# A change to a kernel

A Trainium2 kernel in raw Bass. Each change is traced through the code before it is run; then its result is given, and at the end why.

## The inputs

From the reference program:

~~~python
kernel_name = 'mk_adj_preln_d4_adj_r2_3b94be'
~~~

The reference program's inputs, by name, type and shape:

~~~text
x: float32 [8, 1024, 128]
adj: int32 [1024, 1024]
L0_gnn_Ws: float32 [128, 64]
L0_gnn_Wt: float32 [128, 64]
L0_gnn_Wc: float32 [128, 128]
L1_gnn_Wq: float32 [128, 128]
L1_gnn_Wk: float32 [128, 128]
L1_gnn_Wv: float32 [128, 128]
L1_gnn_Wo: float32 [128, 128]
L1_gnn_bo: float32 [128]
L2_gnn_W: float32 [128, 128]
L2_gnn_a: float32 [256, 1]
L2_gnn_node_weights: float32 [1024]
L2_gnn_node_bias: float32 [1024]
L2_gnn_ln_gamma: float32 [128]
L2_gnn_ln_beta: float32 [128]
L3_gnn_W: float32 [128, 128]
L3_gnn_a: float32 [256, 1]
~~~

## The kernel

This version passes the check below. Parts that the changes do not touch are left out, as marked.

~~~python
from contextlib import ExitStack
import numpy as np
import concourse.bass as bass
from concourse import mybir
from concourse.alu_op_type import AluOpType as ALU
ACT = mybir.ActivationFunctionType
F32, F16, BF16, I32 = mybir.dt.float32, mybir.dt.float16, mybir.dt.bfloat16, mybir.dt.int32
P = 128
B = 8
N = 1024
D = 128
T = N // P
HALF = 512
BIG = 1.0e30
EPS = 1e-5
SPLIT = 64.0
VSCALE = 256.0
SHIFT = 1024.0
PBIAS = float(12 * np.log(2.0))
ALPHA = 0.2
def build(nc, x, adj, adj_t, w_st, w_c, w_q, w_k, w_v, w_o, b_o, w_2, a_2, nw, nb, gamma, beta, w_3, w_3t, a_3, out):
    with ExitStack() as ctx:
        x_sb = ctx.enter_context(nc.sbuf_tensor("x_sb", [P, B * T, D], F32))
        mask_a = ctx.enter_context(nc.sbuf_tensor("mask_a", [P, T, N], BF16))
        mask_t = ctx.enter_context(nc.sbuf_tensor("mask_t", [P, T, N], BF16))
        ident_f = ctx.enter_context(nc.sbuf_tensor("ident_f", [P, P], F32))
        ident_b = ctx.enter_context(nc.sbuf_tensor("ident_b", [P, P], BF16))
        ident_h = ctx.enter_context(nc.sbuf_tensor("ident_h", [P, P], F16))
        shared = dict(x_sb=x_sb, mask_a=mask_a, mask_t=mask_t, ident_f=ident_f, ident_b=ident_b, ident_h=ident_h)
        set_up(nc, x, adj, adj_t, **shared)
        score_layer(nc, Score("L0", heads=1, maps=2, work_banks=1, rot=2, pool=(3,)),
                    dict(qk=[w_st], v=w_c), **shared)
        score_layer(nc, Score("L1", heads=4, maps=4, work_banks=2, rot=4, pool=(1, 4, 7)),
                    dict(qk=[w_q, w_k], v=w_v, o=w_o, b=b_o), **shared)
        gat_layer(nc, Gat("L2", gated=True), dict(v=w_2, s=a_2, gate=nw, shift=nb, gamma=gamma, beta=beta), **shared)
        gat_layer(nc, Gat("L3", gated=False), dict(v=w_3, vt=w_3t, s=a_3), **shared)
        finish(nc, x_sb, out)
def set_up(nc, x, adj, adj_t, x_sb, mask_a, mask_t, ident_f, ident_b, ident_h):
    RING = 4
    with ExitStack() as ctx:
        ring = ctx.enter_context(nc.sbuf_tensor("adj_ring", [P, RING, N], I32))
        x_in = ctx.enter_context(nc.semaphore("x_in"))
        adj_in = [ctx.enter_context(nc.semaphore(f"adj_in{r}")) for r in range(RING)]
        masked = ctx.enter_context(nc.semaphore("masked"))
        blank = ctx.enter_context(nc.semaphore("blank"))
        block = ctx.enter_context(nc.Block())
        @block.sync
        def _(sp):
            for k in range(2 * T):
                if k >= RING:
                    sp.wait_ge(masked, k - RING + 1)
                src = (adj, adj_t)[k // T]
                nc.sync.dma_start(ring[:, k % RING], src[(k % T) * P:(k % T + 1) * P, :]).then_inc(adj_in[k % RING], 16)
        @block.scalar
        def _(act):
            for b in range(B):
                nc.scalar.dma_start(x_sb[:, b * T:(b + 1) * T], x[b].rearrange("(t p) d -> p t d", p=P)).then_inc(x_in, 16)
            act.wait_ge(x_in, 16 * B)
        @block.vector
        def _(dve):
            for k in range(2 * T):
                dve.wait_ge(adj_in[k % RING], 16 * (k // RING + 1))
                nc.vector.tensor_scalar((mask_a, mask_t)[k // T][:, k % T], ring[:, k % RING], 0.0, -BIG,
                                        ALU.is_le, ALU.mult).then_inc(masked, 1)
        @block.gpsimd
        def _(pool):
            for ident in (ident_f, ident_b, ident_h):
                nc.gpsimd.memset(ident[:], 0.0).then_inc(blank, 1)
            for k, ident in enumerate((ident_f, ident_b, ident_h)):
                pool.wait_ge(blank, k + 1)
                nc.gpsimd.affine_select(out=ident[:], in_=ident[:], compare_op=ALU.not_equal, fill=1.0,
                                        base=0, pattern=[[-1, P]], channel_multiplier=1)
class Score:
    def __init__(self, name, heads, maps, work_banks, rot, pool):
        self.name, self.heads, self.maps, self.work_banks, self.rot, self.pool = name, heads, maps, work_banks, rot, pool
        self.batches = maps // heads
        self.iters = B // self.batches
        self.steps = T * maps
        self.dh = D // heads
        self.multi = heads > 1
        self.mrow = 96 if self.multi else 64
        self.projections = 4 if self.multi else 2
        self.vw = 2 * self.dh + 1
        self.aw = self.vw if self.multi else self.dh + 1
        self.acc_per_bank = 4 if self.multi else 3
        self.acc_banks = -(-T // self.acc_per_bank)
        self.root_lag = 2 if self.multi else 1
        self.pre = list(range(-(rot + 24) if self.multi else -(rot + 14), 0))
    def norm_at(self, part, s, later=0):
        if self.multi:
            return 0 if part == "pre" and s == self.pre[0] + later else 1 if part == "body" and s == 1 + later else None
        m, t = divmod(s - later + self.rot + 14, T)
        return m if t == 0 and m >= 0 and (part != "last" or m < self.maps) else None
    def work(self, part, s):
        prologue = [("T", 0), ("T", 1)] + [("QK", k) for k in range(self.projections)] + [("V", 0), ("V", 1)]
        got = []
        if self.multi:
            if part == "pre" and s - self.pre[0] < 10:
                j = s - self.pre[0] - 2
                return [(kind, 0, k) for kind, k in prologue[j:j + 1]] if j >= 0 else []
            m, t = divmod(s + self.rot + 12, T)
            if t == 0:
                got += [("M", m - 1, 0), ("M", m - 1, 1)]
            got += [("S1", m, 2 * t), ("S1", m, 2 * t + 1)]
            got = [g for g in got if g[1] >= 0 and (part != "last" or g[1] < self.maps)]
            if part == "body" and 4 <= s < 12:
                got.append((prologue[s - 4][0], 1, prologue[s - 4][1]))
            if part != "pre":
                got = {29: [("OT", 0, 0)], 30: [("OT", 0, 1)], 31: [("WO", 0, 0), ("WO", 0, 1)]}.get(s, []) + got
            return got
        m, t = divmod(s + self.rot + 8, T)
        first, count = [(0, 1), (1, 2), (3, 1), (4, 2), (6, 1), (7, 1), (8, 0), (8, 0)][t]
        if t == 6:
            got += [("M", m, 0), ("M", m, 1)]
        for k in range(first, first + count):
            got += [("S1", m, 2 * k), ("S1", m, 2 * k + 1)]
        m, t = divmod(s + self.rot + 13, T)
        first, count = {0: (0, 2), 1: (2, 2), 3: (4, 1), 4: (5, 1)}.get(t, (0, 0))
        got += [(kind, m, k) for kind, k in prologue[first:first + count]]
        return [g for g in got if g[1] >= 0 and (part != "last" or g[1] < self.maps)]
    def uses(self, part):
        steps = self.pre if part == "pre" else range(self.steps)
        return [g for s in steps for g in self.work(part, s)]
def rsqrt_steps(pool, nc, mean_var, rvar, guess, rstd, root_s, done, var_ready, tick):
    NEWTON = 4
    WAITS = 3 + 4 * NEWTON - 1
    tmp = guess[:].bitcast(F32)
    def inverse_root(b):
        k = [b * WAITS]
        def step(instruction):
            instruction.then_inc(root_s, 1)
# ... lines 132 to 148 left out
def score_layer(nc, sc, w, x_sb, mask_a, mask_t, ident_f, ident_b, ident_h):
    NS, S, L, dh, multi = sc.maps, sc.steps, sc.name, sc.dh, sc.multi
    PLACES = 4
    EXP_SCALE = 1.0 / SPLIT ** 2 / (float(np.sqrt(dh)) if multi else 1.0)
    KH = sc.projections + 2
    N_QK = len(w["qk"])
    N_ST = 1 if multi else 2
    S1_ROWS = [96] if multi else [128, 64]
    S2_ROWS = [97] if multi else [128, 65]
    USES = {part: sc.uses(part) for part in ("pre", "body", "last")}
    N_PRE, N_BODY = len(USES["pre"]), len(USES["body"])
    assert N_BODY % sc.work_banks == 0
    with ExitStack() as ctx:
        def sb(name, shape, dt):
            return ctx.enter_context(nc.sbuf_tensor(f"{L}_{name}", shape, dt))
        def ps(name, shape, dt=F32):
            return ctx.enter_context(nc.psum_tensor(f"{L}_{name}", shape, dt))
        def sem(name):
            return ctx.enter_context(nc.semaphore(f"{L}_{name}"))
# ... lines 168 to 179 left out
        stage_lo = [sb(f"stage_lo{k}", [P, N], F16) for k in range(N_QK)]
        stage_v = sb("stage_v", [P, sc.heads, T, sc.vw], F16)
        st_q = [[sb(f"st_q{m}_{k}", [P, N], F16) for k in range(N_ST)] for m in range(NS)]
        st_k = [[sb(f"st_k{m}_{k}", [P, N], F16) for k in range(N_ST)] for m in range(NS)]
# ... lines 184 to 236 left out
        plo_pool = sem("plo_pool")
        av_done = sem("av_done")
        acc_lo = sem_multi("acc_lo")
        ep_s = sem("ep_s")
        acc_free = sem("acc_free")
        o_ready = sem_multi("o_ready")
        xb_ready = sem_multi("xb_ready")
        def map_no(i, m):
            return i * NS + m
        def batch_no(i, m):
            return i * sc.batches + m // sc.heads
        def wait_released(eng, i, kind, m, k):
            if kind == "T":
                eng.wait_ge(h_ready, 2 * (i * sc.batches + m) + k + 1)
            elif kind == "QK":
                eng.wait_ge(qk_ready, sc.projections * (i * sc.batches + m) + k + 1)
            elif kind == "V":
                eng.wait_ge(v_ready, 2 * (i * sc.batches + m) + k + 1)
            elif kind == "S1":
                eng.wait_ge(s1_done, 2 * T * map_no(i, m) + k + 1)
            elif kind == "M":
                eng.wait_ge(m_row, 2 * map_no(i, m) + k + 1)
            elif kind == "OT":
                eng.wait_ge(ot_ready, 2 * i + k + 1)
            elif kind == "WO":
                eng.wait_ge(x_done, 2 * i + k + 1)
        def use_no(part, i, n):
            return n if part == "pre" else N_PRE + i * N_BODY + n
        def bank_of(part, n):
            return (n if part == "pre" else N_PRE + n) % sc.work_banks
        def pooled(t):
            return sum(a <= t for a in sc.pool)
        def wait_low(eng, i, u):
            m, t = divmod(u, T)
            if t in sc.pool:
                eng.wait_ge(plo_pool, map_no(i, m) * pooled(T - 1) + pooled(t))
            else:
                eng.wait_ge(plo_dve, map_no(i, m) * (T - pooled(T - 1)) + t + 1 - pooled(t))
        def parts(eng, body):
            body("pre", 0, sc.pre)
            with eng.Fori(0, sc.iters - 1) as i:
                body("body", i, range(S))
            body("last", sc.iters - 1, range(S))
        def has(part, u):
            return u >= 0 and (part != "last" or u < S)
        block = ctx.enter_context(nc.Block())
        @block.sync
        def _(sp):
            for dst, src in [*zip(w_qk, w["qk"]), (w_v, w["v"])] + ([(w_o, w["o"]), (b_o, w["b"])] if multi else []):
                sp.dma_start(dst[:], src).then_inc(w_in, 16)
            sp.wait_ge(ready, 1)
            def fill_stack(i, m):
                slot, h = m % NS, m % sc.heads
                sp.wait_ge(qk_ready, sc.projections * batch_no(i, m) + sc.projections)
                if multi:
                    rows = slice(h * dh, (h + 1) * dh)
                    moves = [(st_q[slot][0], stage_hi[0], rows, 0), (st_q[slot][0], stage_hi[0], rows, dh),
                             (st_q[slot][0], stage_lo[0], rows, 2 * dh), (st_k[slot][0], stage_hi[1], rows, 0),
                             (st_k[slot][0], stage_lo[1], rows, dh), (st_k[slot][0], stage_hi[1], rows, 2 * dh)]
                else:
                    q, k = slice(0, 64), slice(64, 128)
                    moves = [(st_q[slot][0], stage_hi[0], q, 0), (st_q[slot][0], stage_lo[0], q, 64),
                             (st_k[slot][0], stage_hi[0], k, 0), (st_k[slot][0], stage_hi[0], k, 64),
                             (st_q[slot][1], stage_hi[0], q, 0), (st_k[slot][1], stage_lo[0], k, 0)]
                for dst, src, rows, at in moves:
                    sp.dma_start(dst[at:at + rows.stop - rows.start, :], src[rows, :]).then_inc(st_in[slot], 16)
            def fill_values(i, m):
                sp.wait_ge(v_ready, 2 * batch_no(i, m) + 2)
                sp.dma_start(v_sl[m % NS][:], stage_v[:, m % sc.heads]).then_inc(v_in[m % NS], 16)
            def body(part, i, steps):
                for s in steps:
                    if multi and part == "pre" and s == steps[0]:
                        for m in range(NS):
                            fill_stack(i, m)
                            fill_values(i, m)
                    elif multi and part == "body" and s in (13, 14, 21, 28):
                        m = (13, 14, 21, 28).index(s)
                        sp.wait_ge(av_done, (map_no(i, m) + 1) * T)
                        fill_stack(i, NS + m)
                        fill_values(i, NS + m)
                    elif not multi:
                        m, t = divmod(s + sc.rot + 10, T)
                        if t == 0 and m >= 0 and (part != "last" or m < NS):
                            if m >= NS:
                                sp.wait_ge(s2_full, map_no(i, m - 1) * T)
                            fill_stack(i, m)
                        m, t = divmod(s + sc.rot + 8, T)
                        if t == 0 and m >= 0 and (part != "last" or m < NS):
                            if m >= NS:
                                sp.wait_ge(av_done, map_no(i, m - 1) * T)
                            fill_values(i, m)
            parts(sp, body)
        @block.tensor
        def _(pe):
            pe.wait_ge(ready, 2)
            def take_bank(part, i, n):
                uses, back = USES[part], n - sc.work_banks
                if back >= 0:
                    wait_released(pe, i, *uses[back])
                elif part != "pre":
                    wait_released(pe, 0, *USES["pre"][N_PRE + back])
                    wait_released(pe, i - 1, *USES["body"][N_BODY + back])
                return wk[:, bank_of(part, n)]
            def work(part, i, n, kind, m, k):
                bank = take_bank(part, i, n)
                if kind == "T":
                    pe.wait_ge(ln_ready, T * (i * sc.batches + m) + 4 * k + 4)
                    for t in range(4):
                        last = pe.transpose(bank[:, t * P:(t + 1) * P], hn[:, 4 * k + t], ident_f[:])
                elif kind == "QK":
                    pe.wait_ge(h_ready, 2 * (i * sc.batches + m) + 2)
                    last = pe.matmul(bank, w_qk[k // 2][:], h_t[:, k % 2 * HALF:(k % 2 + 1) * HALF], start=True,
                                     stop=True)
                elif kind == "V":
                    for t in range(4):
                        last = pe.matmul(bank[:, t * P:(t + 1) * P], h_t[:, (4 * k + t) * P:(4 * k + t + 1) * P], w_v[:],
                                         start=(t == 0), stop=(t == 3), skip_group_check=True)
                elif kind == "S1":
                    slot, t, half = m % NS, k // 2, k % 2
                    if k == 0:
                        pe.wait_ge(st_in[slot], (i + m // NS + 1) * 6 * 16)
                    for j, r in enumerate(S1_ROWS):
                        last = pe.matmul(bank, st_q[slot][j][0:r, t * P:(t + 1) * P],
                                         st_k[slot][j][0:r, half * HALF:(half + 1) * HALF],
                                         start=(j == 0), stop=(j == N_ST - 1))
                elif kind == "M":
                    pe.wait_ge(m_col, map_no(i, m) + 1)
                    for t in range(4):
                        last = pe.matmul(bank[sc.mrow:sc.mrow + 1, t * P:(t + 1) * P],
                                         mneg[:, m % NS, 4 * k + t:4 * k + t + 1], ident_h[:], start=(t == 0),
                                         stop=(t == 3), skip_group_check=True)
                elif kind == "OT":
                    pe.wait_ge(o_ready, map_no(i, NS))
                    for t in range(4):
                        last = pe.transpose(bank[:, t * P:(t + 1) * P], o[:, 4 * k + t], ident_f[:])
                elif kind == "WO":
                    pe.wait_ge(ot_ready, 2 * i + k + 1)
                    for t in range(4):
                        last = pe.matmul(bank[:, t * P:(t + 1) * P], o_t[:, (4 * k + t) * P:(4 * k + t + 1) * P], w_o[:],
                                         start=(t == 0), stop=(t == 3), skip_group_check=True)
                last.then_inc(wk_full, 1)
            def values(part, i, u):
                m, t = divmod(u, T)
                slot = m % NS
                if t == 0:
                    pe.wait_ge(v_in[slot], (i + m // NS + 1) * 16)
                    pe.wait_ge(acc_free, map_no(i, m) + 1)
                pe.wait_ge(phi_done, i * S + u + 1)
                wait_low(pe, i, u)
                v = v_sl[slot]
                for n in range(T):
                    hi = p_hi[:, u % PLACES, n * P:(n + 1) * P]
                    lo = p_lo[:, u % PLACES, n * P:(n + 1) * P]
                    first = t == 0 and n % sc.acc_per_bank == 0
                    pe.matmul(acc_tile(n, 0, sc.aw), hi, v[:, t, 0:sc.aw], start=first, stop=False,
                              skip_group_check=True)
                    if not multi:
                        pe.matmul(acc_tile(n, 0, dh), hi, v[:, t, dh + 1:], start=False, stop=False,
                                  skip_group_check=True)
                    last = pe.matmul(acc_tile(n, 0, dh + 1), lo, v[:, t, 0:dh + 1], start=False, stop=(t == T - 1),
                                     skip_group_check=True)
                last.then_inc(av_done, 1)
            def scores(part, i, u):
                m, t = divmod(u, T)
                slot = m % NS
                if u >= 2:
                    pe.wait_ge(phi_done, i * S + u - 1)
                if t == 0:
                    pe.wait_ge(m_row, 2 * map_no(i, m) + 2)
                for half in range(2):
                    cols = slice(half * HALF, (half + 1) * HALF)
                    pe.matmul(s2[:, u % 2, cols], ident_b[:], mask_t[:, t, cols], start=True, stop=False)
                    for j, r in enumerate(S2_ROWS):
                        last = pe.matmul(s2[:, u % 2, cols], st_k[slot][j][0:r, t * P:(t + 1) * P],
                                         st_q[slot][j][0:r, cols], start=False, stop=(j == N_ST - 1))
                last.then_inc(s2_full, 1)
            def body(part, i, steps):
                n = 0
                for s in steps:
                    for kind, m, k in sc.work(part, s):
                        work(part, i, n, kind, m, k)
                        n += 1
                    if has(part, s + sc.rot):
                        values(part, i, s + sc.rot)
                    if has(part, s + sc.rot + 2):
                        scores(part, i, s + sc.rot + 2)
            parts(pe, body)
        @block.scalar
        def _(act):
            act.wait_ge(ready, 1)
            def work(part, i, n, kind, m, k):
                bank = wk[:, bank_of(part, n)]
                act.wait_ge(wk_full, use_no(part, i, n) + 1)
                b = i * sc.batches + m
                if kind == "T":
                    act.activation(h_t[:, k * HALF:(k + 1) * HALF], bank, ACT.Relu).then_inc(h_ready, 1)
                elif kind == "OT":
                    act.activation(o_t[:, k * HALF:(k + 1) * HALF], bank, ACT.Copy).then_inc(ot_ready, 1)
                elif kind == "QK":
                    if k == 0 and not (part == "pre" and m == 0):
                        for slot in (range(NS) if multi else [(m - 1) % NS]):
                            act.wait_ge(st_in[slot], (i + 1 if multi else i + (m - 1) // NS + 1) * 6 * 16)
                    act.activation(stage_hi[k // 2][:, k % 2 * HALF:(k % 2 + 1) * HALF], bank, ACT.Copy)\
                       .then_inc(hi_done, 1)
                elif kind == "V":
                    if k == 0 and not (part == "pre" and m == 0):
                        for slot in (range(NS) if multi else [(m - 1) % NS]):
                            act.wait_ge(v_in[slot], (i + 1 if multi else i + (m - 1) // NS + 1) * 16)
                    act.activation(stage_v[:, :, 4 * k:4 * k + 4, 0:dh].rearrange("p h t d -> p t h d"),
                                   bank.rearrange("p (t h d) -> p t h d", t=4, h=sc.heads), ACT.Copy)\
                       .then_inc(hi_done, 1)
            def probabilities(part, i, u):
                act.wait_ge(s2_full, i * S + u + 1)
                if u >= PLACES:
                    wait_low(act, i, u - PLACES)
                act.activation(p32[:, u % PLACES], s2[:, u % 2], ACT.Exp, bias=pbias[:], scale=EXP_SCALE)\
                   .then_inc(p32_done, 1)
                act.activation(p_hi[:, u % PLACES], s2[:, u % 2], ACT.Exp, bias=pbias[:], scale=EXP_SCALE)\
                   .then_inc(phi_done, 1)
            def low_columns(i, m):
                act.wait_ge(av_done, (map_no(i, m) + 1) * T)
                act.wait_ge(acc_free, map_no(i, m) + 1)
                for bank in range(sc.acc_banks):
                    src, tiles = acc_cols(bank, dh + 1, sc.aw)
                    act.activation(lo_sum[:, tiles], src, ACT.Copy).then_inc(acc_lo, 1)
            def body(part, i, steps):
                n = 0
                for s in steps:
                    for kind, m, k in sc.work(part, s):
                        if kind in ("T", "QK", "V", "OT"):
                            work(part, i, n, kind, m, k)
                        n += 1
                    u = s + sc.rot
                    if multi and has(part, u) and u % T == T - 1:
                        low_columns(i, u // T)
                    if has(part, u + 2):
                        probabilities(part, i, u + 2)
            parts(act, body)
        @block.vector
        def _(dve):
            dve.memset(pbias[:], PBIAS).then_inc(acc_free, 1)
            for m in range(NS):
                dve.memset(st_k[m][-1][sc.mrow:sc.mrow + 1, :], SHIFT)
            dve.memset(stage_v[:, :, :, dh], VSCALE).then_inc(ready, 1)
            dve.wait_ge(w_in, 16 * (N_QK + 1 + 2 * multi))
            for t in w_qk:
                dve.tensor_scalar(t[:], t[:], SPLIT, None, ALU.mult)
            dve.tensor_scalar(w_v[:], w_v[:], VSCALE, None, ALU.mult).then_inc(ready, 1)
            def norm_stats(i, m):
# ... lines 486 to 495 left out
            def norm_rows(i, m):
# ... lines 497 to 499 left out
                for t in range(T):
                    dve.tensor_scalar(hn[:, t], x_sb[:, b * T + t], mean_var[:, t, 0:1], rstd[:, t:t + 1],
                                      ALU.subtract, ALU.mult).then_inc(ln_ready, 1)
            def work(part, i, n, kind, m, k):
                bank = wk[:, bank_of(part, n)]
                half = slice(k % 2 * HALF, (k % 2 + 1) * HALF)
                if kind == "QK":
                    dve.wait_ge(hi_done, (i * sc.batches + m) * KH + k + 1)
                    dve.tensor_tensor(stage_lo[k // 2][:, half], bank, stage_hi[k // 2][:, half], ALU.subtract)\
                       .then_inc(qk_ready, 1)
                elif kind == "V":
                    dve.wait_ge(hi_done, (i * sc.batches + m) * KH + sc.projections + k + 1)
                    tiles = slice(4 * k, 4 * k + 4)
                    dve.tensor_tensor(stage_v[:, :, tiles, dh + 1:].rearrange("p h t d -> p t h d"),
                                      bank.rearrange("p (t h d) -> p t h d", t=4, h=sc.heads),
                                      stage_v[:, :, tiles, 0:dh].rearrange("p h t d -> p t h d"),
                                      ALU.subtract).then_inc(v_ready, 1)
                elif kind == "S1":
                    g = m % NS
                    dve.wait_ge(wk_full, use_no(part, i, n) + 1)
                    dve.sem_inc(tick_dve, 1)
                    dve.tensor_tensor_reduce(junk[:, bank_of(part, n)], bank, mask_a[:, k // 2, half], 1.0, -3.0e38, ALU.add, ALU.max,
                                             mx_half[:, g, k % 2, k // 2:k // 2 + 1]).then_inc(s1_done, 1)
                    if k == 2 * T - 1:
                        dve.wait_ge(s1_done, 2 * T * (map_no(i, m) + 1))
                        dve.tensor_tensor(mx[:, g], mx_half[:, g, 0], mx_half[:, g, 1], ALU.max).then_inc(mx_s, 1)
                        dve.wait_ge(mx_s, map_no(i, m) + 1)
                        dve.tensor_scalar(mneg[:, g], mx[:, g], -1.0 / SHIFT, None, ALU.mult).then_inc(m_col, 1)
                elif kind == "M":
                    dve.wait_ge(wk_full, use_no(part, i, n) + 1)
                    dve.tensor_copy(st_q[m % NS][-1][sc.mrow:sc.mrow + 1, half], bank[sc.mrow:sc.mrow + 1, :])\
                       .then_inc(m_row, 1)
                elif kind == "WO":
                    dve.wait_ge(wk_full, use_no(part, i, n) + 1)
                    dve.wait_ge(xb_ready, i + 1)
                    xs = x_sb[:, bass.ds(i * T + 4 * k, 4)]
                    dve.tensor_tensor(xs, xs, bank.rearrange("p (t d) -> p t d", t=4), ALU.add).then_inc(x_done, 1)
            def low_parts(i, u):
                dve.wait_ge(phi_done, i * S + u + 1)
                dve.tensor_tensor(p_lo[:, u % PLACES], p32[:, u % PLACES], p_hi[:, u % PLACES], ALU.subtract)\
                   .then_inc(plo_dve, 1)
            def head_output(i, m):
                g, h = map_no(i, m), m % sc.heads
                for bank in range(sc.acc_banks):
                    dve.wait_ge(acc_lo, g * sc.acc_banks + bank + 1)
# ... lines 545 to 552 left out
            def batch_output(i, m):
                g = map_no(i, m)
                dve.wait_ge(av_done, (g + 1) * T)
                for bank in range(sc.acc_banks):
                    den, tiles = acc_cols(bank, dh, dh + 1)
                    last = dve.reciprocal(rec[:, tiles].unsqueeze(2), den)
                last.then_inc(ep_s, 1)
                dve.wait_ge(ep_s, g + 1)
                for t in range(T):
                    xs = x_sb[:, g * T + t]
                    last = dve.scalar_tensor_tensor(out=xs, in0=acc_tile(t, 0, dh), scalar=rec[:, t:t + 1], in1=xs,
                                                    op0=ALU.mult, op1=ALU.add)
                last.then_inc(acc_free, 1)
            def body(part, i, steps):
                n = 0
                for s in steps:
                    if sc.norm_at(part, s) is not None:
                        norm_stats(i, sc.norm_at(part, s))
                    if sc.norm_at(part, s, sc.root_lag) is not None:
                        norm_rows(i, sc.norm_at(part, s, sc.root_lag))
                    for kind, m, k in sc.work(part, s):
                        work(part, i, n, kind, m, k)
                        n += 1
                    u = s + sc.rot
                    if has(part, u + 2) and (u + 2) % T not in sc.pool:
                        low_parts(i, u + 2)
                    if has(part, u) and u % T == T - 1:
                        (head_output if multi else batch_output)(i, u // T)
            parts(dve, body)
        @block.gpsimd
        def _(pool):
            if multi:
                pool.wait_ge(w_in, 16 * (N_QK + 3))
            def low_parts(i, u):
                pool.wait_ge(phi_done, i * S + u + 1)
                pool.tensor_tensor(p_lo[:, u % PLACES], p32[:, u % PLACES], p_hi[:, u % PLACES], ALU.subtract)\
                    .then_inc(plo_pool, 1)
            inverse_root = rsqrt_steps(pool, nc, mean_var, rvar, guess, rstd, root_s, rstd_ready, var_ready, tick_pool)
            def add_bias(b):
                pool.wait_ge(ln_ready, T * (b + 1))
                xs = x_sb[:, bass.ds(b * T, T)]
                pool.tensor_tensor(xs, xs, b_o[:].unsqueeze(1).to_broadcast([P, T, D]), ALU.add).then_inc(xb_ready, 1)
            def body(part, i, steps):
                for s in steps:
                    if sc.norm_at(part, s) is not None:
                        inverse_root(i * sc.batches + sc.norm_at(part, s))
                    if multi and sc.norm_at(part, s, sc.root_lag + 1) is not None:
                        add_bias(i + sc.norm_at(part, s, sc.root_lag + 1))
                    u = s + sc.rot + 2
                    if has(part, u) and u % T in sc.pool:
                        low_parts(i, u)
            parts(pool, body)
def finish(nc, x_sb, out):
    with nc.semaphore("stored") as stored, nc.Block() as block:
        @block.sync
        def _(sp):
            for b in range(B):
                sp.dma_start(out[b].rearrange("(t p) d -> p t d", p=P), x_sb[:, b * T:(b + 1) * T]).then_inc(stored, 16)
            sp.wait_ge(stored, 16 * B)
class Gat:
    maps, steps, iters, LAG = 2, 2 * T, B // 2, 2
    def __init__(self, name, gated):
        self.name, self.gated = name, gated
        self.pre = list(range(-16, 0))
        first = -13 if gated else -11
        self.order = {first: [("T", 0), ("T", 1)], first + 1: [("V", 0), ("V", 1)],
                      -8: [("SB", 0), ("SB", 1)], -7: [("SC", 0), ("SA", 0), ("SA", 1)],
                      -2: [("CR", 0), ("CR", 1)]}
        if gated:
            self.order[-9] = [("T2", 0), ("T2", 1)]
        self.first = first
    def lead(self, part, s, n):
        m, t = divmod(s + self.LAG + n, T)
        return m if t == 0 and m >= 0 and (part != "last" or m < self.maps) else None
    def work(self, part, s):
        return [(kind, self.lead(part, s, -at), k) for at in sorted(self.order, reverse=True)
                if self.lead(part, s, -at) is not None for kind, k in self.order[at]]
    def uses(self, part):
        steps = self.pre if part == "pre" else range(self.steps)
        return [g for s in steps for g in self.work(part, s)]
def gat_layer(nc, sc, w, x_sb, mask_a, mask_t, ident_f, ident_b, ident_h):
    S, L, gated, NS = sc.steps, sc.name, sc.gated, sc.maps
    PLACES = 4
    USES = {part: sc.uses(part) for part in ("pre", "body", "last")}
    N_PRE, N_BODY = len(USES["pre"]), len(USES["body"])
    VW = D + 1
    APB = 3
    ACC_BANKS = -(-T // APB)
    with ExitStack() as ctx:
        def sb(name, shape, dt):
            return ctx.enter_context(nc.sbuf_tensor(f"{L}_{name}", shape, dt))
        def ps(name, shape, dt=F32):
            return ctx.enter_context(nc.psum_tensor(f"{L}_{name}", shape, dt))
        def sem(name):
            return ctx.enter_context(nc.semaphore(f"{L}_{name}"))
# ... lines 648 to 731 left out
        av_done = sem("av_done")
# ... lines 733 to 756 left out
        def parts(eng, body):
            body("pre", 0, sc.pre)
            with eng.Fori(0, sc.iters - 1) as i:
                body("body", i, range(S))
            body("last", sc.iters - 1, range(S))
        def has(part, u):
            return u >= 0 and (part != "last" or u < S)
        block = ctx.enter_context(nc.Block())
        @block.sync
        def _(sp):
            loads = [(w_v, w["v"])]
            loads += [(w_s, w["s"]), (gate, w["gate"]), (shift, w["shift"]), (gamma, w["gamma"]), (beta, w["beta"])] \
                if gated else [(w_vt, w["vt"]), (a_s, w["s"])]
            for dst, src in loads:
                sp.dma_start(dst[:], src).then_inc(w_in, 16)
            sp.wait_ge(ready, 2)
            def body(part, i, steps):
                for s in steps:
                    m = sc.lead(part, s, 6)
                    if m is not None:
                        sp.wait_ge(staged, per_stage * (i * NS + m + 1))
                        sp.sem_inc(tick_sp, 1)
                        if part != "pre":
                            sp.wait_ge(acc_free, i * NS + m)
                        sp.dma_start(v_sl[m % 2][:], stage_v[:]).then_inc(v_in[m % 2], 16)
            parts(sp, body)
        @block.tensor
        def _(pe):
            if gated:
                pe.wait_ge(ready, 3)
            else:
                pe.wait_ge(w_in, 16 * 3)
                pe.matmul(wk[:, 0:2], w_vt[:], a_s[:], start=True, stop=True).then_inc(fold, 1)
                pe.wait_ge(ready, 3)
            def work(part, i, n, kind, m, k):
                b = i * NS + m
                if n > 0:
                    wait_released(pe, i, *USES[part][n - 1])
                elif part != "pre":
                    wait_released(pe, 0, *USES["pre"][-1])
                    wait_released(pe, i - 1, *USES["body"][-1])
                half = slice(k * HALF, (k + 1) * HALF)
# ... lines 799 to 826 left out
                last.then_inc(wk_full, 1)
            def values(part, i, u):
                m, t = divmod(u, T)
                if t == 0:
                    pe.wait_ge(v_in[m % 2], (i + m // 2 + 1) * 16)
                    pe.wait_ge(acc_free, i * NS + m + 1)
                pe.wait_ge(p_done, i * S + u + 1)
                for n in range(T):
                    last = pe.matmul(acc_tile(n, 0, VW), p[:, u % PLACES, n * P:(n + 1) * P], v_sl[m % 2][:, t],
                                     start=(t == 0 and n % APB == 0), stop=(t == T - 1), skip_group_check=True)
                last.then_inc(av_done, 1)
            def scores(part, i, u):
                m, t = divmod(u, T)
                if u >= 2:
                    pe.wait_ge(z_done, i * S + u - 1)
                if t == 0:
                    pe.wait_ge(cr_ready, 2 * (i * NS + m) + 2)
                for half in (slice(0, HALF), slice(HALF, N)):
                    pe.matmul(s2[:, u % 2, half], ident_b[:], mask_t[:, t, half], start=True, stop=False)
                    last = pe.matmul(s2[:, u % 2, half], ones[:], c_row[:, m % 2, half], start=False, stop=True)
                last.then_inc(s2_full, 1)
            def body(part, i, steps):
                n = 0
                for s in steps:
                    for kind, m, k in sc.work(part, s):
                        work(part, i, n, kind, m, k)
                        n += 1
                    if has(part, s):
                        values(part, i, s)
                    if has(part, s + sc.LAG):
                        scores(part, i, s + sc.LAG)
            parts(pe, body)
        @block.scalar
        def _(act):
            act.wait_ge(ready, 3)
            def work(part, i, n, kind, m, k):
                act.wait_ge(wk_full, use_no(part, i, n) + 1)
                b = i * NS + m
                half = slice(k * HALF, (k + 1) * HALF)
                if kind == "T":
                    act.activation(h_t[:, half], wk[:], ACT.Copy if gated else ACT.Relu).then_inc(h_ready, 1)
                elif kind == "V":
                    dst = raw if gated else stage_v
                    if not gated and k == 0 and not (part == "pre" and m == 0):
                        act.wait_ge(v_in[(m - 1) % 2], (i + (m - 1) // 2 + 1) * 16)
                    act.activation(dst[:, 4 * k:4 * k + 4, 0:D], wk[:].rearrange("p (t d) -> p t d", t=4), ACT.Copy)\
                       .then_inc(v_ready, 1)
                elif kind == "T2":
                    act.activation(v_t[:, half], wk[:], ACT.Copy).then_inc(t2_ready, 1)
                elif kind == "SC":
                    if m >= 2:
                        act.wait_ge(p_done, (b - 1) * T)
                    cols = wk[:, 0:2 * T].rearrange("p (t s) -> p t s", s=2)
                    act.activation(s1_col[:, m % 2].unsqueeze(2), cols[:, :, 0:1], ACT.Copy)
                    act.activation(s2_rise[:, m % 2].unsqueeze(2), cols[:, :, 1:2], ACT.Copy, scale=1.0 - ALPHA)
                    act.activation(s2_slope[:, m % 2].unsqueeze(2), cols[:, :, 1:2], ACT.Copy, scale=ALPHA)\
                       .then_inc(sc_ready, 1)
                elif kind == "SB":
                    act.activation(s2_all[:, m % 2, half], wk[:], ACT.Copy).then_inc(sb_ready, 1)
                elif kind == "SA":
                    act.activation(s1_all[:, m % 2, half], wk[:], ACT.Copy).then_inc(sa_ready, 1)
                elif kind == "CR":
                    act.activation(c_row[:, m % 2, half], wk[0:1, :], ACT.Copy).then_inc(cr_ready, 1)
            def rises(i, u):
                m, t = divmod(u, T)
                if t == 0:
                    act.wait_ge(sa_ready, 2 * (i * NS + m) + 2)
                act.activation(r[:, u % PLACES], s1_all[:, m % 2], ACT.Relu, bias=s2_rise[:, m % 2, t:t + 1],
                               scale=1.0 - ALPHA).then_inc(r_done, 1)
            def probabilities(i, u):
                m, t = divmod(u, T)
                act.wait_ge(z_done, i * S + u + 1)
                act.activation(p[:, u % PLACES], z[:, u % PLACES], ACT.Exp, bias=s2_slope[:, m % 2, t:t + 1])\
                   .then_inc(p_done, 1)
            def elu(i, m):
                act.wait_ge(acc_free, i * NS + m + 2)
                act.activation(neg[:], hp[:], ACT.Relu, scale=-1.0).then_inc(neg_s, 1)
                act.wait_ge(neg_s, i * NS + m + 1)
                act.activation(neg[:], neg[:], ACT.Exp, scale=-1.0).then_inc(elu_ready, 1)
            def body(part, i, steps):
                n = 0
                for s in steps:
                    for kind, m, k in sc.work(part, s):
                        work(part, i, n, kind, m, k)
                        n += 1
                    if has(part, s + sc.LAG):
                        rises(i, s + sc.LAG)
                    if has(part, s + sc.LAG - 1):
                        probabilities(i, s + sc.LAG - 1)
                    if gated and has(part, s) and s % T == T - 1:
                        elu(i, s // T)
            parts(act, body)
        @block.vector
        def _(dve):
# ... lines 921 to 1002 left out
            def output(i, m):
                b = i * NS + m
                dve.wait_ge(av_done, (b + 1) * T)
                for bank in range(ACC_BANKS):
                    n = min(APB, T - bank * APB)
                    den = acc[:, bank, 0:n * VW].rearrange("p (t c) -> p t c", t=n)[:, :, D:VW]
                    last = dve.reciprocal(rec[:, bank * APB:bank * APB + n].unsqueeze(2), den)
                last.then_inc(xa_s, 1)
                dve.wait_ge(xa_s, (b + 1) if not gated else 2 * b + 1)
                for t in range(T):
                    xs = x_sb[:, b * T + t]
# ... lines 1014 to 1026 left out
            def body(part, i, steps):
                for s in steps:
                    for at, act_on in ((14 if gated else 12, norm_stats), (13 if gated else 11, norm_rows)):
                        if sc.lead(part, s, at) is not None:
                            act_on(i, sc.lead(part, s, at))
                    if gated and sc.lead(part, s, 11) is not None:
                        project_stats(i, sc.lead(part, s, 11))
                    if gated and sc.lead(part, s, 10) is not None:
                        project_rows(i, sc.lead(part, s, 10))
                    for at in (6, 5, 4, 3):
                        if sc.lead(part, s, at) is not None:
                            for t in (2 * (6 - at), 2 * (6 - at) + 1):
                                neighbours(i, sc.lead(part, s, at), t)
                    if has(part, s + sc.LAG):
                        sums(i, s + sc.LAG)
                    if has(part, s) and s % T == T - 1:
                        output(i, s // T)
            parts(dve, body)
        @block.gpsimd
        def _(pool):
            pool.wait_ge(w_in, 16 * (6 if gated else 3))
            root = rsqrt_steps(pool, nc, mean_var, rvar, guess, rstd, root_s, rstd_ready, var_ready, tick_pool)
            if gated:
                root2 = rsqrt_steps(pool, nc, mean_var2, rvar2, guess2, rstd2, root2_s, rstd2_ready, var2_ready,
                                    tick_pool)
            def body(part, i, steps):
                for s in steps:
                    m = sc.lead(part, s, 14 if gated else 12)
                    if m is not None:
                        root(i * NS + m)
                    m = sc.lead(part, s, 13)
                    if gated and m is not None:
                        pool.wait_ge(ln_dve, i * NS + m + 1)
                        pool.tensor_tensor(hn[:], hn[:], shift[:].unsqueeze(2).to_broadcast([P, T, D]), ALU.add)\
                            .then_inc(ln_ready, 1)
                    m = sc.lead(part, s, 11)
                    if gated and m is not None:
                        root2(i * NS + m)
                    m = sc.lead(part, s, 10)
                    if gated and m is not None:
                        b = i * NS + m
                        pool.wait_ge(n2_ready, b + 1)
                        pool.tensor_tensor(raw[:], raw[:], gamma[:].unsqueeze(1).to_broadcast([P, T, D]), ALU.mult)\
                            .then_inc(gb_s, 1)
                        if not (part == "pre" and m == 0):
                            pool.wait_ge(v_in[(m - 1) % 2], (i + (m - 1) // 2 + 1) * 16)
                        pool.wait_ge(gb_s, b + 1)
                        pool.tensor_tensor(stage_v[:, :, 0:D], raw[:], beta[:].unsqueeze(1).to_broadcast([P, T, D]),
                                           ALU.add).then_inc(staged, 1)
            parts(pool, body)
def kernel(x, adj, L0_gnn_Ws, L0_gnn_Wt, L0_gnn_Wc, L1_gnn_Wq, L1_gnn_Wk, L1_gnn_Wv, L1_gnn_Wo, L1_gnn_bo, L2_gnn_W,
# ... lines 1078 to 1094 left out
    args = {k: nc.dram_tensor(k, v.shape, mybir.dt.from_np(v.dtype), kind="ExternalInput").ap() for k, v in arrays.items()}
    out = nc.dram_tensor("out", (B, N, D), F32, kind="ExternalOutput").ap()
# ... lines 1097 to 1099 left out
~~~

## The check

Each version is built for the chip and then run in the instruction-level simulator with its race detector on. The run must end, and the outputs must be finite and agree with the reference within bounds. A version can fail by a data race, a semaphore race, a deadlock, NaN or inf, wrong values, a read of memory that it has not written, or a refusal by the build. The simulator fills memory that was never written with NaN and refuses most reads of bytes that still belong to an earlier tile. The race detector takes semaphore waits and drains, with what follows from them, as order. Queue order serves between TensorE's matmuls and transposes, except in the row-tile case below; on another engine it does not order a compute instruction's write after an earlier compute instruction's read, whatever the distance. It also counts as data races, when nothing orders them, two engines on one PSUM bank and 32-partition quadrant, reads included; two matmuls from different row tiles of one tiling mode into one bank and quadrant; and two Pool instructions in which different Q7 cores both read or both write the same 16 partitions, the cores being counted from each operand's start partition. A wait on an engine's compute instruction covers its earlier compute instructions. Most reads of SBUF or PSUM bytes last written under another tensor's name are refused, padding included.

## Change 1, to the kernel above

~~~diff
--- before.py
+++ after.py
@@ -28,9 +28,9 @@
         ident_h = ctx.enter_context(nc.sbuf_tensor("ident_h", [P, P], F16))
         shared = dict(x_sb=x_sb, mask_a=mask_a, mask_t=mask_t, ident_f=ident_f, ident_b=ident_b, ident_h=ident_h)
         set_up(nc, x, adj, adj_t, **shared)
-        score_layer(nc, Score("L0", heads=1, maps=2, work_banks=1, rot=2, pool=(3,)),
+        score_layer(nc, Score("L0", heads=1, maps=2, work_banks=1, rot=0, pool=(1, 3, 5, 7)),
                     dict(qk=[w_st], v=w_c), **shared)
-        score_layer(nc, Score("L1", heads=4, maps=4, work_banks=2, rot=4, pool=(1, 4, 7)),
+        score_layer(nc, Score("L1", heads=4, maps=4, work_banks=2, rot=3, pool=(1, 3, 5, 7)),
                     dict(qk=[w_q, w_k], v=w_v, o=w_o, b=b_o), **shared)
         gat_layer(nc, Gat("L2", gated=True), dict(v=w_2, s=a_2, gate=nw, shift=nb, gamma=gamma, beta=beta), **shared)
         gat_layer(nc, Gat("L3", gated=False), dict(v=w_3, vt=w_3t, s=a_3), **shared)
@@ -71,6 +71,7 @@
                 nc.gpsimd.affine_select(out=ident[:], in_=ident[:], compare_op=ALU.not_equal, fill=1.0,
                                         base=0, pattern=[[-1, P]], channel_multiplier=1)
 class Score:
+    LOW, AHEAD = 2, 3
     def __init__(self, name, heads, maps, work_banks, rot, pool):
         self.name, self.heads, self.maps, self.work_banks, self.rot, self.pool = name, heads, maps, work_banks, rot, pool
         self.batches = maps // heads
@@ -85,38 +86,41 @@
         self.acc_per_bank = 4 if self.multi else 3
         self.acc_banks = -(-T // self.acc_per_bank)
         self.root_lag = 2 if self.multi else 1
-        self.pre = list(range(-(rot + 24) if self.multi else -(rot + 14), 0))
+        self.pre = list(range(-(rot + 24) if self.multi else -(rot + 16), 0))
+    def before(self, s, n):
+        return divmod(s + self.rot + self.AHEAD + n, T)
     def norm_at(self, part, s, later=0):
         if self.multi:
             return 0 if part == "pre" and s == self.pre[0] + later else 1 if part == "body" and s == 1 + later else None
-        m, t = divmod(s - later + self.rot + 14, T)
+        m, t = self.before(s - later, 13)
         return m if t == 0 and m >= 0 and (part != "last" or m < self.maps) else None
     def work(self, part, s):
         prologue = [("T", 0), ("T", 1)] + [("QK", k) for k in range(self.projections)] + [("V", 0), ("V", 1)]
-        got = []
         if self.multi:
             if part == "pre" and s - self.pre[0] < 10:
                 j = s - self.pre[0] - 2
                 return [(kind, 0, k) for kind, k in prologue[j:j + 1]] if j >= 0 else []
-            m, t = divmod(s + self.rot + 12, T)
+            m, t = self.before(s, 11)
+            got = [("S1", m, 2 * t), ("S1", m, 2 * t + 1)]
+            m, t = self.before(s, 2)
             if t == 0:
-                got += [("M", m - 1, 0), ("M", m - 1, 1)]
-            got += [("S1", m, 2 * t), ("S1", m, 2 * t + 1)]
+                got += [("M", m, 0), ("M", m, 1)]
             got = [g for g in got if g[1] >= 0 and (part != "last" or g[1] < self.maps)]
             if part == "body" and 4 <= s < 12:
                 got.append((prologue[s - 4][0], 1, prologue[s - 4][1]))
             if part != "pre":
-                got = {29: [("OT", 0, 0)], 30: [("OT", 0, 1)], 31: [("WO", 0, 0), ("WO", 0, 1)]}.get(s, []) + got
+                got += [("OT", 0, 0), ("OT", 0, 1)] if s == 30 else []
+                got = ([("WO", 0, 0), ("WO", 0, 1)] if s == 31 else []) + got
             return got
-        m, t = divmod(s + self.rot + 8, T)
-        first, count = [(0, 1), (1, 2), (3, 1), (4, 2), (6, 1), (7, 1), (8, 0), (8, 0)][t]
-        if t == 6:
-            got += [("M", m, 0), ("M", m, 1)]
-        for k in range(first, first + count):
-            got += [("S1", m, 2 * k), ("S1", m, 2 * k + 1)]
-        m, t = divmod(s + self.rot + 13, T)
-        first, count = {0: (0, 2), 1: (2, 2), 3: (4, 1), 4: (5, 1)}.get(t, (0, 0))
-        got += [(kind, m, k) for kind, k in prologue[first:first + count]]
+        got = []
+        for n, uses in ((7, [("S1", k) for k in (0, 1, 2)]), (6, [("S1", k) for k in (3, 4, 5)]),
+                        (5, [("S1", k) for k in (6, 7, 8)]), (4, [("S1", k) for k in (9, 10, 11)]),
+                        (3, [("S1", k) for k in (12, 13)]), (2, [("S1", k) for k in (14, 15)]),
+                        (1, [("M", 0), ("M", 1)]), (11, [("T", 0)]), (10, [("T", 1)]), (9, [("QK", 0), ("QK", 1)]),
+                        (8, [("V", 0), ("V", 1)])):
+            m, t = self.before(s, n)
+            if t == 0:
+                got += [(kind, m, k) for kind, k in uses]
         return [g for g in got if g[1] >= 0 and (part != "last" or g[1] < self.maps)]
     def uses(self, part):
         steps = self.pre if part == "pre" else range(self.steps)
@@ -279,6 +283,13 @@
             body("last", sc.iters - 1, range(S))
         def has(part, u):
             return u >= 0 and (part != "last" or u < S)
+        def ordered(part, s):
+            got = [(kind, m, k) for kind, m, k in sc.work(part, s)]
+            if has(part, s + sc.rot):
+                got.insert(2, ("values", 0, 0))
+            if has(part, s + sc.rot + sc.AHEAD):
+                got.insert(sc.work_banks == 1, ("scores", 0, 0))
+            return got
         block = ctx.enter_context(nc.Block())
         @block.sync
         def _(sp):
@@ -309,18 +320,18 @@
                         for m in range(NS):
                             fill_stack(i, m)
                             fill_values(i, m)
-                    elif multi and part == "body" and s in (13, 14, 21, 28):
-                        m = (13, 14, 21, 28).index(s)
-                        sp.wait_ge(av_done, (map_no(i, m) + 1) * T)
-                        fill_stack(i, NS + m)
-                        fill_values(i, NS + m)
+                    elif multi and part == "body" and s == 0:
+                        for m in range(NS):
+                            sp.wait_ge(av_done, (map_no(i, m) + 1) * T)
+                            fill_stack(i, NS + m)
+                            fill_values(i, NS + m)
                     elif not multi:
-                        m, t = divmod(s + sc.rot + 10, T)
+                        m, t = sc.before(s, 8)
                         if t == 0 and m >= 0 and (part != "last" or m < NS):
                             if m >= NS:
                                 sp.wait_ge(s2_full, map_no(i, m - 1) * T)
                             fill_stack(i, m)
-                        m, t = divmod(s + sc.rot + 8, T)
+                        m, t = sc.before(s, 6)
                         if t == 0 and m >= 0 and (part != "last" or m < NS):
                             if m >= NS:
                                 sp.wait_ge(av_done, map_no(i, m - 1) * T)
@@ -413,13 +424,14 @@
             def body(part, i, steps):
                 n = 0
                 for s in steps:
-                    for kind, m, k in sc.work(part, s):
-                        work(part, i, n, kind, m, k)
-                        n += 1
-                    if has(part, s + sc.rot):
-                        values(part, i, s + sc.rot)
-                    if has(part, s + sc.rot + 2):
-                        scores(part, i, s + sc.rot + 2)
+                    for kind, m, k in ordered(part, s):
+                        if kind == "scores":
+                            scores(part, i, s + sc.rot + sc.AHEAD)
+                        elif kind == "values":
+                            values(part, i, s + sc.rot)
+                        else:
+                            work(part, i, n, kind, m, k)
+                            n += 1
             parts(pe, body)
         @block.scalar
         def _(act):
@@ -462,15 +474,16 @@
             def body(part, i, steps):
                 n = 0
                 for s in steps:
-                    for kind, m, k in sc.work(part, s):
-                        if kind in ("T", "QK", "V", "OT"):
-                            work(part, i, n, kind, m, k)
-                        n += 1
+                    for kind, m, k in ordered(part, s):
+                        if kind == "scores":
+                            probabilities(part, i, s + sc.rot + sc.AHEAD)
+                        elif kind != "values":
+                            if kind in ("T", "QK", "V", "OT"):
+                                work(part, i, n, kind, m, k)
+                            n += 1
                     u = s + sc.rot
                     if multi and has(part, u) and u % T == T - 1:
                         low_columns(i, u // T)
-                    if has(part, u + 2):
-                        probabilities(part, i, u + 2)
             parts(act, body)
         @block.vector
         def _(dve):
@@ -566,16 +579,20 @@
             def body(part, i, steps):
                 n = 0
                 for s in steps:
+                    u = s + sc.rot
+                    uses = sc.work(part, s)
+                    for kind, m, k in uses[:2]:
+                        work(part, i, n, kind, m, k)
+                        n += 1
+                    if has(part, u + sc.LOW) and (u + sc.LOW) % T not in sc.pool:
+                        low_parts(i, u + sc.LOW)
+                    for kind, m, k in uses[2:]:
+                        work(part, i, n, kind, m, k)
+                        n += 1
                     if sc.norm_at(part, s) is not None:
                         norm_stats(i, sc.norm_at(part, s))
                     if sc.norm_at(part, s, sc.root_lag) is not None:
                         norm_rows(i, sc.norm_at(part, s, sc.root_lag))
-                    for kind, m, k in sc.work(part, s):
-                        work(part, i, n, kind, m, k)
-                        n += 1
-                    u = s + sc.rot
-                    if has(part, u + 2) and (u + 2) % T not in sc.pool:
-                        low_parts(i, u + 2)
                     if has(part, u) and u % T == T - 1:
                         (head_output if multi else batch_output)(i, u // T)
             parts(dve, body)
@@ -598,7 +615,7 @@
                         inverse_root(i * sc.batches + sc.norm_at(part, s))
                     if multi and sc.norm_at(part, s, sc.root_lag + 1) is not None:
                         add_bias(i + sc.norm_at(part, s, sc.root_lag + 1))
-                    u = s + sc.rot + 2
+                    u = s + sc.rot + sc.LOW
                     if has(part, u) and u % T in sc.pool:
                         low_parts(i, u)
             parts(pool, body)
~~~

### Trace

1. Hunks, in order.
- L0 becomes `rot=0, pool=(1,3,5,7)`; L1 becomes `rot=3` with the same pool.
- `LOW, AHEAD = 2, 3` are added. L0's `pre` becomes `range(-16, 0)`, and L1's evaluates to `range(-27, 0)`. `before` is new.
- `norm_at` and `work` are re-timed (wk bank uses, M, OT, WO).
- `ordered` interleaves scores and values with the uses.
- SP fills of st_q/st_k/v_sl move.
- PE and ACT bodies follow `ordered`; scores and probabilities run 3 ahead of values.
- DVE puts low_parts after two uses and the norms after all uses. Pool uses `LOW`.
- No tensor, shape or semaphore is new, so no space sum is needed.

2. L0 timetable, from `before(s,n) = divmod(s+3+n, 8)`, for map m:
- stats at s=8m-16, rows at 8m-15, T0 at 8m-14, T1 at 8m-13, QK at 8m-12, V at 8m-11.
- S1 from 8m-10 to 8m-5 in groups 3,3,3,3,2,2, which makes 16. M at 8m-4.
- scores(u) at s=u-3, so the first of map m is at 8m-3; values(u) at s=u.
- Every producer precedes its consumer by a step. Maps 0 and 1 begin in pre, maps 2 and 3 in the body, and `g[1] < self.maps` trims the last part.

3. L1 timetable:
- The prologue occupies s=-25..-18, since `j` runs 0..7.
- S1 of map m runs 8m-17..8m-10, M at 8m-8, scores(8m) at 8m-6, values(8m) at 8m-3.
- The body has 64 S1, 8 M, 8 prologue uses, 2 OT and 2 WO: 84, even, so `assert N_BODY % sc.work_banks == 0` holds.

4. Do the loop seams in `take_bank` still agree?
- L0: pre ends at s=-1 with S1 k=3,4,5 of m=1. The body ends at s=15 with k=3,4,5 of m=3. At i=0 both ask for s1_done 16+6=22.
- L1: pre ends with S1(2,0),(2,1), needing 33 and 34. The body ends with S1(6,0),(6,1), which at i=0 gives 16*(4*(-1)+6)+1 and +2, again 33 and 34. The seams match.

5. What does `ordered` yield?
- With one bank: use, scores, use, values, the rest. With two banks: scores, use, use, values, the rest.
- With no uses and one bank, values precede scores.
- PE and ACT skip the inserted names when counting `n`. DVE walks `sc.work` in the same order, so bank and wk_full numbers agree.

6. Does running 3 ahead break the four places of p32/p_hi/p_lo?
- Probabilities(u) write place u%4, whose earlier owner is u-4. PE issues scores(u) in step u-rot-3, and values(u-4) belongs to step u-rot-4.
- `act.wait_ge(s2_full, i * S + u + 1)` therefore covers those reads.
- The low writers wait on phi_done of u, which lies behind that. The margin is exactly one step, and it closes.

7. One branch looks unsafe. In L0's body at s=0, u=3, so `if u >= PLACES` is false even for i>=1.
- ACT then writes p32[3] with no `wait_low` for the previous iteration's u=15. Can Pool still be reading it?
- PE's values of that u=15 ran `wait_low(pe, i, u)` in the preceding step, before scores(3).
- The s2_full wait on ACT thus inherits Pool's completion. The missing direct wait is redundant.

8. s2 has two places. Scores(u) wait `phi_done, i * S + u - 1`, so probabilities(u-2) are done. ACT issued them two steps earlier, so this neither collides nor deadlocks. The smallest body u is 3, so `u >= 2` always takes the wait there.

9. Pool split. For t=2, DVE's count is 4*map+3-1=4*map+2; for t=3, Pool's is 4*map+2. Odd places belong always to Pool and even ones to DVE, and both layers use the same counts.

10. L0 fills. fill_stack(m) at 8m-11 waits s2_full=8(m-1), reached at step 8m-12.
- That covers the scores and S1 of m-2 in the slot.
- fill_values(m) at 8m-9 waits av_done=8(m-1), reached in step 8m-9.
- V(m) on ACT at 8m-11 waits for v_in of m-1, issued at 8m-17. These advance without a cycle.

11. L1 fills now stand at s=0. SP only issues DMAs here, so early waits block nobody else.
- Map 4's fill needs av_done of map 0 (step 4), qk_ready (step 9) and v_ready (step 11). S1(4,0) comes at step 15.
- Map 5 needs step 12, used at 23; map 6 step 20, used at 31; map 7 step 28, used at next step 7.
- Next QK waits st_in of all slots, so stage_hi and stage_lo are not overwritten early.

12. Output of L1. values(31) and head_output of map 3 fall at s=28; OT at 30 waits `o_ready`.
- WO at 31 comes first in the uses and takes the OT banks after ot_ready. S1(6,*) then waits x_done.
- The next head_output writes o at next step 4, after DVE's wait on WO's wk_full, which is behind the OT reads on PE. The interior lines of head_output are left out, but this order does not rest on them.

13. Norms after uses. L1 rows end step -25 or 3, before T1; T0 at -25 simply waits ln_ready, and DVE does nothing for T.
- L0 rows end step 8m-15; T0 is next.
- Pool's root waits on stats at the end of the same DVE step. That step's uses need only lows from two or more steps earlier, so no cycle forms.
- norm_stats and norm_rows interiors are left out. hn's earlier PE reads are nevertheless behind DVE's earlier hi_done waits.

14. acc. values at t=0 waits acc_free from the previous step's end, where DVE has finished its uses. ACT low_columns follows its probabilities in that same step and needs only av_done. PE's two uses ahead of values wait on releases that precede head_output.

15. PSUM sharing in wk. QK and V banks are read by ACT, then by DVE after `hi_done`, and PE returns after qk_ready or v_ready. The Trainium skill says any two engines on one bank and quadrant collide; these waits separate them. The junk slot follows the bank, so its rewrite is behind s1_done through wk_full.

16. M at row 64 or 96 follows m_col. Its DVE write into st_q is behind PE's old scores of that slot through wk_full, and the DMA touches other rows.

17. No fault is found. The riskiest access is ACT's overwrite of p32[3] at L0's loop seam, closed by PE's `wait_low(pe, i, u)` before scores and `act.wait_ge(s2_full, ...)`. The forecast is a pass, with a little doubt left for the omitted norm and head_output lines.

Verdict before the run: it passes the check (chance of passing: 88 in 100).

### Result

The version passed the check.

## Why change 1 passed

A near version failed with a data race:

~~~text
RaceCondition: Single-core race (core 0)
WRITE(L0_v1) without proper synchronization with prior op READ(L0_v1) which is PE instruction #630, but this WRITE is only synchronized with PE instructions through #606. The current op is SDMA packets on HWDGE queue of SP (qSPDynamicHW) engines 0,1,2,3,4,5,6,7,8,9,10,11,12,13,14,15 (#45 on engine 0).
Prior Instruction I-1187 :  PE Matmult out=[dt.float32@L0_acc_set+1153:[[1536, 128], [1, 129]]] in=[dt.float16@L0_v1_set+1285:[[2056, 128], [1, 129]], dt.float16@L0_p_lo_set+1920:[[4096, 128], [1, 128]]] start_tensor_calc=False stop_tensor_calc=False tile_size=(128, 128) tile_position=(0, 0)  update:S[L0_av_done]++1
[cut]
~~~

From that version to this one:

~~~diff
--- before.py
+++ after.py
@@ -110,5 +110,6 @@
                 got.append((prologue[s - 4][0], 1, prologue[s - 4][1]))
             if part != "pre":
-                got += {30: [("OT", 0, 0), ("OT", 0, 1)], 31: [("WO", 0, 0), ("WO", 0, 1)]}.get(s, [])
+                got += [("OT", 0, 0), ("OT", 0, 1)] if s == 30 else []
+                got = ([("WO", 0, 0), ("WO", 0, 1)] if s == 31 else []) + got
             return got
         got = []
@@ -331,5 +332,5 @@
                                 sp.wait_ge(s2_full, map_no(i, m - 1) * T)
                             fill_stack(i, m)
-                        m, t = sc.before(s, 4)
+                        m, t = sc.before(s, 6)
                         if t == 0 and m >= 0 and (part != "last" or m < NS):
                             if m >= NS:
~~~

The tightest place is L0's `fill_values`, whose `av_done` wait sits under `if m >= NS:`. With `NS = 2`, that is safe only while maps 0 and 1 are filled in "pre". `m, t = sc.before(s, 6)` makes s + 9 = 8m: m = 0 and 1 at s = -9 and -1, m = 2 and 3 at s = 7 and 15. Every fill in the loop therefore waits `map_no(i, m - 1) * T`, and the last part fills nothing.

With `sc.before(s, 4)` the fill falls at s = 8m - 7: m = 1 lands at s = 1 of every body trip and of the last part. There `m >= NS` is false, the wait is skipped, and from i = 1 slot 1 still has readers from the previous trip.

The message fits. Offset 1285 is 5 × 257, so t = 5; `p_lo` offset 1920 is place 1, tile 7: u = 13, in map 1's values. Its end, #630, is 24 matmuls after #606, the size of one `values` call. #606 is likely the end of `V` in step 13, covered through `v_ready`. The printed `wk`-order edit is in the multi-head branch and does not touch this pair. The deciding rule, that a DMA write must be ordered after PE's reads, comes from the message; the gate comes from the code.

On a chip. No chip run of this version is shown, and a pass in the simulator leaves that open.

The trace in hindsight. The forecast was right. Step 10 decided it: `fill_values` at 8m-9, `av_done` 8(m-1), reached in step 8m-9, all of which recount correctly. Its formula puts map 1 at s = -1, inside "pre", but the step never tested `if m >= NS:`, the condition that the near version broke. Step 14 is inexact: it says `low_columns` needs only `av_done`, but the code also has `act.wait_ge(acc_free, map_no(i, m) + 1)`; `values` already waited for that count at t = 0 of the same map, so the step's conclusion stands. Steps 12 and 13 leaned partly on left-out lines of `head_output`, `norm_stats` and `norm_rows`; the pass settles that doubt for the simulator. The p32 seam named in step 17 is sound but is not where the near version failed.

To carry over. When a software-pipelined fill is re-timed and its slot wait is guarded by a map index, list which indices fall in the prologue and which in the loop; an index below the guard that slides into the loop loses its wait from the second trip on.
